# A change to a kernel

A Trainium2 kernel in Tile for eight cores. Each change is traced through the code before it is run; then its result is given, and at the end why.

## The inputs

From the reference program:

~~~python
kernel_name = 'mk_xattn_ffn_d1_seqx_r2_9a7529'
~~~

The reference program's inputs, by name, type and shape, before any split over the cores:

~~~text
x: bfloat16 [4, 1024, 512]
ctx_1024: bfloat16 [4, 1024, 512]
L0_ffn_weight: bfloat16 [512, 512]
~~~

## The kernel

This version passes the check below.

~~~python
import ml_dtypes
import numpy as np
import concourse.bass as bass
from concourse import mybir
from concourse.libnrt import logical_to_physical_core_id, get_dma_mask_from_physical, PhysicalAddress
BF = mybir.dt.bfloat16
F32 = mybir.dt.float32
ALU = mybir.AluOpType
ACTF = mybir.ActivationFunctionType
ET = mybir.EngineType
P = 128
D = 512
NJ = 4
OW = 64
LN_EPS = 1e-5
QOFF = 192.0
def input_shard_spec():
    return {
        "x": (("core_a", "core_b"), None, None),
        "ctx_1024": (("core_a", "core_b"), None, None),
        "L0_ffn_weight": (("core_a", "core_b", "hbm"), None),
    }
def _tables():
    h = np.array([[1.0]])
    while h.shape[0] < P:
        h = np.block([[h, h], [h, -h]])
    z = h.copy()
    z[:, 0] = 0.0
    return np.concatenate([z, h, z, -h, h, h, h, -h], 1).astype(ml_dtypes.bfloat16)
class _Chip:
    def __init__(self, arm):
        self.rank = arm.logical % 8
        self.base = arm.logical - self.rank
        self.arm = arm
    def to(self, rank):
        tgt = PhysicalAddress.from_phys(
            logical_to_physical_core_id(self.base + rank, self.arm.node_id_4), node_id=self.arm.node_id_4)
        return tgt, get_dma_mask_from_physical(self.arm.pa.phys, tgt.phys)
    def engines_from(self, rank):
        src = logical_to_physical_core_id(self.base + rank, self.arm.node_id_4)
        return bin(get_dma_mask_from_physical(src, self.arm.pa.phys)).count("1")
ARRIVE = [[(0, 2), (1,), (3,)], [(0,), (2,), (1,), (3,)], [(0,), (2,), (1,), (3,)], [(0,), (2,), (1,), (3,)]]
HALVED = (1, 2)
OWN = (0, 2)
AFTER = {(0, (3,)): 0, (2, (0,)): 1, (3, (0,)): 2}
SHARERS = (1, 2, 2, 1)
DVE_KE = ()
DVE_Q = {(0, 0), (0, 1), (1, 0), (2, 0), (3, 0)}
DVE_XE = ()
ROTATE = (0, 1, 2)
ROTATE2 = (1, 2)
ORDER = """
KT0a KE0a LS0a LS0b LQ0 LR0 XQ0 KT0b KE0b LS1a Q0a Q0b KT1a KE1a LQ1 WABS SC0_0 XK1 LR1 XQ1 SM0_0 SC1_0 KT3a WT
SE1_0 Q1a XN1 KT2a KE2a XK2 AT0_0 X10 BF0 WY KE3a WC WS LS2a LQ2 AT1_0 SC1_2 SM1_2 SC2_0 LR2 WTR XK3 WE XT0 XE0
SE2_0 Q2a AT1_2 SC2_4 WX X11 LS3a SQ0 XN2 SD0 SM2_4 HD0 SQ1 SD1 MX0 LQ3 XQ2 QM0 AT2_0 QZ0 AT2_4 SC3_0 SE3_0 BF1 X12
SC3_6 LR3 BG1 XT1 QT0 Q3a SC3_4 RF0 XE1 HD1 BF2 BG2 QE0 FF0 RF1 OS0 SE3_4 XT2 AT3_0 SQ2 SD2 XN3 MX1 QM1 RF2 OUT0
SM3_6 SHIP0 QZ1 QT1 XE2 HD2 QE1 AT3_4 AT3_6 MX2 QM2 QZ2 FF1 XQ3 X13a XT3a XE3a X13b XT3b OS1 OUT1a SHIP1a XE3b OUT1b
QT2 QE2 SHIP1b HD3a HD3b MX3a SQ3 MX3b SD3 RF3 MF3 FF2 QM3 QZ3a QT3a OS2 OUT2a OUT2b QZ3b SHIP2a SHIP2b QE3a QT3b
FF3q FF3p QE3b FF3a OS3 OUT3a SHIP3a FF3b OUT3b SHIP3b
"""
def kernel(tc, ins, outs):
    nc = tc.nc
    x, ctx, w, out = ins["x"], ins["ctx_1024"], ins["L0_ffn_weight"], outs[0]
    h_dram = nc.inline_tensor(_tables(), name="hadamard_table")
    def par(eng):
        return eng.snap(eng.partition_id() % 2)
    with (
        tc.tile_pool(name="const", bufs=1) as const,
        tc.tile_pool(name="psT", bufs=2, space=bass.MemoryType.PSUM) as psT,
        tc.tile_pool(name="psS", bufs=2, space=bass.MemoryType.PSUM) as psS,
        tc.tile_pool(name="psA", bufs=2, space=bass.MemoryType.PSUM) as psA,
        tc.tile_pool(name="psH", bufs=1, space=bass.MemoryType.PSUM) as psH,
        tc.tile_pool(name="psO", bufs=1, space=bass.MemoryType.PSUM) as psO,
    ):
        def buf(name, *shape, dt=BF, p=P):
            return const.tile([p, *shape], dt, name=name)
        J = range(NJ)
        recv = buf("recv", NJ, 8, D)
        eye2 = buf("eye2", 2, 2, P)
        eye = eye2[:, 0, 0, :]
        tri = buf("tri", 2, P)
        mask = buf("mask", 2, P)
        hm = buf("hm", 2, 2, 2, P)
        zero = buf("zero", D)
        w_nat = buf("w_nat", D, p=OW)
        w_mine = buf("w_mine", 4, OW)
        wT = buf("wT", 8, 4, OW)
        KT = buf("KT", 2 * NJ, 4, P)
        Q = buf("Q", 2 * NJ, D)
        xs = [buf(f"xs{j}", 1 if j else 2, D) for j in J]
        ks = [buf(f"ks{j}", 1 if j else 2, D) for j in J]
        xq = [buf(f"xq{j}", D) for j in J]
        scT = [buf(f"scT{j}", 2 * j + 2, P) for j in J]
        x1 = [buf(f"x1{j}", D) for j in J]
        x1T = [buf(f"x1T{j}", 2, 2, P) for j in J]
        y = [buf(f"y{j}", D) for j in J]
        qT = [buf(f"qT{j}", 4, P) for j in J]
        junk = [buf(f"junk{j}", D) for j in J]
        epsc = buf("epsc", 3, dt=F32)
        warm = buf("warm", 1, dt=F32)
        def sm(nm, *shape):
            return [buf(f"{nm}{j}", *shape, dt=F32) for j in J]
        st, mv, rs, rr = sm("st", 2, 6), sm("mv", 2, 2), sm("rs", 2), sm("rr", 3, 2)
        nm, ss, fl, rf, mx, am, qm, osc = (sm(n, 1) for n in ("nm", "ss", "fl", "rf", "mx", "am", "qm", "osc"))
        with tc.collective(replica_groups=[list(range(8))], shared_outs=[recv[:], wT[:], KT[:], Q[:]], sems=3 + sum(len(g) for g in ARRIVE) + len(HALVED)) as cc, \
                tc.manual_schedule(engines={ET.PE, ET.Activation, ET.DVE, ET.Pool, ET.SP}):
            w_sem, sent, p_sems = cc.sems[0], cc.sems[1], cc.sems[2:6]
            out_sems, n = [], 6
            for j in J:
                own = [g for g in ARRIVE[j] if (j, g) not in AFTER]
                out_sems.append({b: cc.sems[n + i] for i, g in enumerate(own) for b in g})
                out_sems[j].update({b: p_sems[AFTER[j, g]] for g in ARRIVE[j] if (j, g) in AFTER for b in g})
                n += len(own)
            upper_sems = dict(zip(HALVED, cc.sems[n:]))
            def rows(t, j):
                return t[0, 256 * j:256 * j + 256, :].rearrange("(i q) d -> i q d", q=2)
            nc.vector.memset(zero[:], 0.0)
            def WU(n):
                pz = psS.tile([P, D], F32, name="ps")
                for _ in range(n):
                    nc.tensor.matmul(pz[:], zero[:, 0:P], zero[:], start=True, stop=True)
            WU(4)
            p_pe = par(nc.tensor)
            WU(1)
            nc.vector.memset(epsc[:, 0:1], LN_EPS)
            nc.vector.memset(epsc[:, 1:2], LN_EPS * D * 1e-10)
            nc.vector.memset(warm[:], 1.0)
            nc.scalar.activation(warm[:], warm[:], ACTF.Sqrt)
            for q in range(2):
                for t, src in ((xs, x), (ks, ctx)):
                    nc.sync.dma_start(out=t[0][:, q, :], in_=rows(src, 0)[:, q, :])
            p_act, p_sp = par(nc.scalar), par(nc.sync)
            for eng, p, load in ((nc.scalar, p_act, ((ks, ctx, 1), (xs, x, 1))),
                                 (nc.sync, p_sp, ((ks, ctx, 2), (xs, x, 2), (ks, ctx, 3), (xs, x, 3)))):
                for t, src, j in load:
                    eng.dma_start(out=t[j][:], in_=rows(src, j)[:, bass.ds(p, 1), :])
                    if eng is nc.scalar and t is xs:
                        eng.dma_start(out=w_nat[:], in_=w[:, :])
            nc.sync.dma_start(out=hm[:], in_=h_dram[:, :].rearrange("p (a b c f) -> p a b c f", a=2, b=2, c=2))
            nc.gpsimd.memset(eye2[:], 1.0)
            nc.gpsimd.memset(eye2[:, 1, 1, :], -1.0)
            nc.gpsimd.affine_select(eye2[:], eye2[:], [[0, 4], [1, P]], ALU.is_equal, 0.0, base=0, channel_multiplier=-1)
            nc.gpsimd.memset(tri[:], 1.0)
            nc.gpsimd.affine_select(tri[:], tri[:], [[1, 2], [1, P]], ALU.is_gt, 0.0, base=0, channel_multiplier=-1)
            p_pool = par(nc.gpsimd)
            own_pool = bass.ds(p_pool, 1)
            nc.gpsimd.tensor_copy(mask[:, 0, :], tri[:, 1, :])
            nc.gpsimd.tensor_copy(mask[:, 1:2, :], tri[:, own_pool, :])
            live, got = {}, {}
            u1 = {j: buf(f"u{j}", D) for j in ROTATE}
            u2 = {j: buf(f"v{j}", D) for j in ROTATE2}
            mx2 = buf("mx2", 2, dt=F32)
            ws = buf("ws", 4, dt=F32, p=OW)
            wabs, wa, wb, wq = (buf(n, D, p=OW) for n in ("wabs", "wa", "wb", "wq"))
            def WABS():
                nc.scalar.activation(wabs[:], w_nat[:], ACTF.Abs, accum_out=ws[:, 0:1])
            def WT():
                v = nc.vector
                v.tensor_scalar(ws[:, 0:1], ws[:, 0:1], 1.0 / D, 1e-5, ALU.mult, ALU.max)
                v.reciprocal(ws[:, 1:2], ws[:, 0:1])
                v.tensor_scalar(ws[:, 2:3], ws[:, 0:1], 1.0 / 7.0, None, ALU.mult)
                v.tensor_scalar(ws[:, 3:4], ws[:, 0:1], -QOFF / 7.0, None, ALU.mult)
            def WY():
                nc.scalar.activation(wa[:], w_nat[:], ACTF.Copy, bias=QOFF, scale=ws[:, 1:2])
            def WC():
                nc.vector.tensor_scalar(wb[:], wa[:], QOFF + 1.0, QOFF - 1.0, ALU.min, ALU.max)
            def WS():
                nc.scalar.activation(wq[:], wb[:], ACTF.Identity, bias=ws[:, 3:4], scale=ws[:, 2:3])
            def WTR():
                live["w"] = pw = psT.tile([P, 4, OW], BF, name="pT")
                for c in range(4):
                    nc.tensor.transpose(pw[:, c, :], wq[:, c * P:(c + 1) * P], eye[0:OW, 0:OW])
            def WE():
                nc.scalar.copy(w_mine[:], live["w"][:])
            def WX():
                for arm in tc.SwitchCoreId([ET.Pool], n=256):
                    chip = _Chip(arm)
                    free, sends = 0xFFFF, []
                    for r in sorted(range(8), key=lambda r: bin(chip.to(r)[1]).count("1")):
                        tgt, m = chip.to(r)
                        mine = [e for e in range(16) if (m & free) >> e & 1][:2]
                        assert len(mine) == 2
                        em = sum(1 << e for e in mine)
                        free &= ~em
                        sends.append(bass.RemoteDMATransfer(
                            dma_engine_mask=em, srcs=[w_mine[:]],
                            dsts=[bass.Dst(wT[:, chip.rank, :, :], rid=tgt.rid, pnc=tgt.pnc, write_sem=w_sem.sem)]))
                    cc.remote_dma_fused(sends, local_sem=sent)
                cc.wait_inc(w_sem, 16, acquire=[wT[:]])
            def KTt(j, q):
                live["kt", j, q] = pk = psT.tile([P, 4, P], BF, name="pT")
                for c in range(4):
                    nc.tensor.transpose(pk[:, c, :], ks[j][:, q, c * P:(c + 1) * P], eye)
            def KE(j, q):
                pk = live["kt", j, q]
                if (j, q) in DVE_KE:
                    nc.vector.tensor_copy(KT[:, 2 * j + q, :, :], pk[:])
                else:
                    nc.scalar.copy(KT[:, 2 * j + q, :, :], pk[:])
            def mine(j):
                return 1 if j else 2
            def sibling(t, j, sem, also=()):
                for arm in tc.SwitchCoreId([ET.Pool], n=256):
                    chip = _Chip(arm)
                    tgt, m = chip.to(chip.rank ^ 1)
                    assert bin(m).count("1") == chip.engines_from(chip.rank ^ 1) == 16
                    cc.remote_dma(t[:, 2 * j + 1], t[:, 2 * j], remote_sem=p_sems[sem], local_sem=sent,
                                  pid=tgt.pnc, routing_id=tgt.rid, dma_engine_mask=m)
                got.setdefault(sem, []).append(t[:, 2 * j + 1])
                if len(got[sem]) == SHARERS[sem]:
                    cc.wait_inc(p_sems[sem], 16 * len(got[sem]), acquire=got[sem])
            def XK(j):
                sibling(KT, j, j - 1)
            def XN(j):
                sibling(Q, j, j)
            def LS(j, q):
                nc.vector.bn_stats(st[j][:, q, :], xs[j][:, q, :])
                nc.vector.bn_aggr(mv[j][:, q, :], st[j][:, q, :])
            def LQ(j):
                nc.scalar.activation(rs[j][:, 0:mine(j)], mv[j][:, 0:mine(j), 1], ACTF.Sqrt, bias=epsc[:, 0:1])
            def LR(j):
                v = slice(0, mine(j))
                nc.vector.reciprocal(rr[j][:, 0, v], rs[j][:, v])
                nc.vector.scalar_tensor_tensor(rr[j][:, 1, v], mv[j][:, v, 0], -1.0, rr[j][:, 0, v], ALU.mult, ALU.mult)
            def QA(j, q):
                e = nc.vector if (j, q) in DVE_Q else nc.gpsimd
                e.tensor_scalar(Q[:, 2 * j + q, :], xs[j][:, q, :], rr[j][:, 0, q:q + 1], rr[j][:, 1, q:q + 1],
                                ALU.mult, ALU.add)
            def XQ(j):
                v, own = slice(0, mine(j)), slice(0, 1) if j else own_pool
                nc.gpsimd.tensor_scalar(rr[j][:, 2, v], rr[j][:, 0, v], 1.0, None, ALU.add)
                nc.gpsimd.tensor_scalar(xq[j][:].rearrange("p (o d) -> p o d", o=1), xs[j][:, own, :],
                                        rr[j][:, 2, own], rr[j][:, 1, own], ALU.mult, ALU.add)
                nc.gpsimd.tensor_scalar(nm[j][:], mv[j][:, own, 0], -1.0, None, ALU.mult)
            def group(j, g):
                return 2 if j < 2 or g >= 4 else 4
            def block(j, i):
                return (0, 1, 2, 4, 3, 5, 6, 7)[i] if j == 3 else i
            def SC(j, g):
                m = group(j, g)
                live["s", j, g] = ps = psS.tile([P, m, P], F32, name="ps")
                for k in range(m):
                    for c in range(4):
                        rhs = KT[:, 2 * j, c, :] if j else KT[:, 0:2, c, :][:, bass.ds(p_pe, 1), :]
                        nc.tensor.matmul(ps[:, k, :], KT[:, block(j, g + k), c, :], rhs, start=(c == 0), stop=(c == 3))
            def SE(j, g):
                m = group(j, g)
                nc.scalar.copy(scT[j][:, g:g + m, :], live["s", j, g][:])
            def SM(j, g):
                nc.vector.tensor_tensor(scT[j][:, g:g + 2, :], live["s", j, g][:], mask[:], ALU.mult)
            def AT(j, g):
                nb = 2 * j + 2
                if g == 0:
                    live["a", j] = psA.tile([P, D], F32, name="pa")
                for b in range(g, g + group(j, g)):
                    nc.tensor.matmul(live["a", j][:], scT[j][:, b, :], Q[:, block(j, b), :], start=(b == 0), stop=(b == nb - 1))
            def X1(j):
                nc.vector.tensor_tensor(x1[j][:], live["a", j][:], xq[j][:], ALU.add)
            def SQ(j):
                nc.scalar.activation(junk[j][:], x1[j][:], ACTF.Square, bias=nm[j][:], accum_out=ss[j][:])
            def SD(j):
                nc.scalar.activation(fl[j][:], ss[j][:], ACTF.Sqrt, bias=epsc[:, 1:2], scale=1e-10)
            def butterfly(dst, src, dim):
                v = [t[:].rearrange("p (a c f) -> p a c f", a=2, c=2) for t in (dst, src)]
                sel = (lambda t, i: t[:, i, :, :]) if dim == 0 else (lambda t, i: t[:, :, i, :])
                for i, op in enumerate((ALU.add, ALU.subtract)):
                    nc.gpsimd.tensor_tensor(sel(v[0], i), sel(v[1], 0), sel(v[1], 1), op)
            def BFLY(j):
                butterfly(u1[j], x1[j], 0)
            def BFLY2(j):
                butterfly(u2[j], u1[j], 1)
            def XT(j):
                if j in u1:
                    u = u2.get(j, u1[j])
                    live["xt", j] = pt = psT.tile([P, 2, 2, P], BF, name="pT")
                    for b in range(2):
                        for a in range(2):
                            c = 2 * a + b
                            nc.tensor.transpose(pt[:, b, a, :], u[:, c * P:(c + 1) * P], eye)
                    return
                live["xt", j] = pt = psT.tile([P, 2, 2, P], F32, name="pT")
                for b in range(2):
                    for a in range(2):
                        c = 2 * a + b
                        nc.tensor.matmul(pt[:, b, :, :], x1[j][:, c * P:(c + 1) * P], eye2[:, a, :, :],
                                         start=(a == 0), stop=(a == 1))
            def XE(j):
                nc.scalar.copy(x1T[j][:], live["xt", j][:])
            def HD(j):
                live["h", j] = ph = psH.tile([P, 2, 2, P], F32, name="ph")
                for a in range(2):
                    for b in range(2):
                        if j in u2:
                            nc.tensor.matmul(ph[:, a, b, :], x1T[j][:, b, a, :], hm[:, a, b if a else 0, b if not a else 0, :],
                                             start=True, stop=True)
                            continue
                        nc.tensor.matmul(ph[:, a, :, :], x1T[j][:, b, a, :], hm[:, a, b, :, :],
                                         start=(b == 0), stop=(b == 1))
            def MX(j):
                nc.vector.tensor_reduce(mx[j][:], live["h", j][:].rearrange("p a c f -> p (a c f)"),
                                        mybir.AxisListType.X, ALU.max, apply_absolute_value=True)
            def QM(j):
                nc.vector.tensor_scalar(am[j][:], mx[j][:], fl[j][:], 1.0 / 7.0, ALU.max, ALU.mult)
                nc.vector.reciprocal(qm[j][:], am[j][:])
            def RF(j):
                nc.vector.reciprocal(rf[j][:], fl[j][:])
            def QZ(j):
                nc.scalar.activation(y[j][:], live["h", j][:].rearrange("p a c f -> p (a c f)"), ACTF.Copy,
                                     bias=QOFF, scale=qm[j][:])
            def OS(j):
                nc.gpsimd.tensor_scalar(osc[j][:], am[j][:], rf[j][:], 7.0 * 1e-5, ALU.mult, ALU.mult)
            def QT(j):
                live["qt", j] = py = psT.tile([P, 4, P], BF, name="pT")
                for c in range(4):
                    nc.tensor.transpose(py[:, c, :], y[j][:, c * P:(c + 1) * P], eye)
            def QE(j):
                nc.vector.tensor_scalar(qT[j][:], live["qt", j][:], -QOFF, 7.0, ALU.add, ALU.min)
            def FF(j, lo, hi):
                live["o", j, lo] = po = psO.tile([P, hi - lo, OW], F32, name="po")
                for c in range(4):
                    nc.tensor.matmul(po[:], qT[j][:, c, :], wT[:, lo:hi, c, :], start=(c == 0), stop=(c == 3))
            def FFh(part):
                lo = 0 if part in "pa" else 4
                if part in "pq":
                    live["o", 3, lo] = (psS if lo else psO).tile([P, 4, OW], F32, name="ps" if lo else "po")
                for c in (0, 1) if part in "pq" else (2, 3):
                    nc.tensor.matmul(live["o", 3, lo][:], qT[3][:, c, :], wT[:, lo:lo + 4, c, :],
                                     start=(c == 0), stop=(c == 3))
            def X1h(j, b):
                v = lambda t: t.rearrange("p (a c f) -> p a c f", a=2, c=2)[:, :, b, :]
                nc.vector.tensor_tensor(v(x1[j][:]), v(live["a", j][:]), v(xq[j][:]), ALU.add)
            def XTh(j, b):
                live["xt", j, b] = pt = psT.tile([P, 2, P], F32, name="pT")
                for a in range(2):
                    c = 2 * a + b
                    nc.tensor.matmul(pt[:], x1[j][:, c * P:(c + 1) * P], eye2[:, a, :, :], start=(a == 0), stop=(a == 1))
            def XEh(j, b):
                if b in DVE_XE:
                    nc.vector.tensor_copy(x1T[j][:, b, :, :], live["xt", j, b][:])
                else:
                    nc.scalar.copy(x1T[j][:, b, :, :], live["xt", j, b][:])
            def HDh(j, a):
                live["h", j, a] = ph = (psH, psS)[a].tile([P, 2, P], F32, name=("ph", "ps")[a])
                for b in range(2):
                    nc.tensor.matmul(ph[:], x1T[j][:, b, a, :], hm[:, a, b, :, :], start=(b == 0), stop=(b == 1))
            def MXh(j, a):
                nc.vector.tensor_reduce(mx2[:, a:a + 1], live["h", j, a][:].rearrange("p c f -> p (c f)"),
                                        mybir.AxisListType.X, ALU.max, apply_absolute_value=True)
            def MF3():
                nc.vector.tensor_scalar(mx[3][:], mx2[:, 0:1], fl[3][:], 1.0 / 7.0, ALU.max, ALU.mult)
            def QM3():
                nc.vector.tensor_scalar(am[3][:], mx2[:, 1:2], 1.0 / 7.0, mx[3][:], ALU.mult, ALU.max)
                nc.vector.reciprocal(qm[3][:], am[3][:])
            def QZh(j, a):
                ph = live["h", j, a][:].rearrange("p c f -> p (c f)")
                yh = y[j][:, 256 * a:256 * a + 256]
                if a:
                    nc.vector.tensor_scalar(yh, ph, qm[j][:], QOFF, ALU.mult, ALU.add)
                else:
                    nc.scalar.activation(yh, ph, ACTF.Copy, bias=QOFF, scale=qm[j][:])
            def QTh(j, a):
                live["qt", j, a] = py = psT.tile([P, 2, P], BF, name="pT")
                for c in range(2):
                    nc.tensor.transpose(py[:, c, :], y[j][:, (2 * a + c) * P:(2 * a + c + 1) * P], eye)
            def QEh(j, a):
                nc.vector.tensor_scalar(qT[j][:, 2 * a:2 * a + 2, :], live["qt", j, a][:], -QOFF, 7.0, ALU.add, ALU.min)
            def OUT(j, lo, hi):
                po = (live["o", j, lo][:] if j == 3 else live["o", j, 0][:, lo:hi, :]).rearrange("p r e -> p (r e)")
                s = slice(lo * OW, hi * OW)
                nc.vector.scalar_tensor_tensor(recv[:, j, 0, s], po, osc[j][:], x1[j][:, s], ALU.mult, ALU.add)
            own_slots = [w_mine[:]] + [t[:, 2 * j] for t in (KT, Q) for j in J[1:]]
            def SHIP(j, lo, hi):
                s = slice(lo * OW, hi * OW)
                for arm in tc.SwitchCoreId([ET.Pool], n=256):
                    chip = _Chip(arm)
                    if chip.rank == 0:
                        if j == 3 and lo:
                            cc.wait_inc(sent, 7 * 16, acquire_for_writing=own_slots, block_collective=True)
                        continue
                    tgt, m = chip.to(0)
                    second = j in HALVED and chip.rank == 5
                    cc.remote_dma(recv[:, j, chip.rank, s], recv[:, j, 0, s],
                                  remote_sem=upper_sems[j] if second else out_sems[j][chip.rank // 2], local_sem=sent,
                                  pid=tgt.pnc, routing_id=tgt.rid, dma_engine_mask=m)
                    if j == 3 and lo:
                        cc.wait_inc(sent, 7 * 16 + 7 * bin(m).count("1"), block_collective=True,
                                    acquire_for_writing=[recv[:, :, 0, :], *own_slots])
            def STORE():
                for arm in tc.SwitchCoreId([ET.Pool, ET.SP], n=256):
                    chip = _Chip(arm)
                    if chip.rank:
                        continue
                    inc = [chip.engines_from(r) if r else 0 for r in range(8)]
                    for j in J:
                        oj = out[:, 256 * j:256 * j + 256, :].rearrange("b (i q) d -> i b q d", q=2)
                        rj = recv[:, j, :, :].rearrange("p (b q) d -> p b q d", q=2)
                        if j in OWN:
                            nc.sync.dma_start(out=oj[:, 0, 0, :], in_=rj[:, 0, 0, :])
                        for g in ARRIVE[j]:
                            if j in HALVED and g == (2,):
                                for q in range(2):
                                    cc.wait_inc(upper_sems[j] if q else out_sems[j][2], 2 * inc[4 + q],
                                                acquire=[recv[:, j, 4 + q, :]])
                                    nc.sync.dma_start(out=oj[:, 2, q, :], in_=rj[:, 2, q, :])
                                continue
                            cc.wait_inc(out_sems[j][g[0]],
                                        (2 if j else 1) * sum(inc[2 * b] + inc[2 * b + 1] for b in g),
                                        acquire=[recv[:, j, max(1, 2 * b):2 * b + 2, :] for b in g])
                            for b in g:
                                q = slice(1, 2) if j in OWN and b == 0 else slice(0, 2)
                                nc.sync.dma_start(out=oj[:, b, q, :], in_=rj[:, b, q, :])
            q_of = {"a": 0, "b": 1}
            half = {"": (0, 8), "a": (0, 4), "b": (4, 8)}
            per_j = {"BF": BFLY, "BG": BFLY2, "LQ": LQ, "LR": LR, "XK": XK, "XN": XN, "XQ": XQ, "X1": X1, "SQ": SQ, "SD": SD, "XT": XT, "XE": XE, "HD": HD,
                     "MX": MX, "QM": QM, "RF": RF, "QZ": QZ, "OS": OS, "QT": QT, "QE": QE}
            per_q = {"KT": KTt, "KE": KE, "LS": LS, "Q": QA}
            per_g = {"SC": SC, "SE": SE, "SM": SM, "AT": AT}
            per_half = {"FF": FF, "OUT": OUT, "SHIP": SHIP}
            halves = {"X1": X1h, "XT": XTh, "XE": XEh, "HD": HDh, "MX": MXh, "QZ": QZh, "QT": QTh, "QE": QEh}
            last = {"MF": MF3, "QM": QM3}
            once = {"WABS": WABS, "WT": WT, "WY": WY, "WC": WC, "WS": WS, "WTR": WTR, "WE": WE, "WX": WX}
            for step in ORDER.split():
                if step[:2] == "WU":
                    WU(int(step[2:]))
                    continue
                if step in once:
                    once[step]()
                    continue
                k = next(i for i, c in enumerate(step) if c.isdigit() and not (step[:2] == "X1" and i == 1))
                op, j, rest = step[:k], int(step[k]), step[k + 1:]
                if step[:3] == "FF3":
                    FFh(rest)
                elif j == 3 and op in halves and rest:
                    halves[op](j, q_of[rest])
                elif j == 3 and op in last:
                    last[op]()
                elif op in per_j:
                    per_j[op](j)
                elif op in per_q:
                    per_q[op](j, q_of[rest])
                elif op in per_g:
                    per_g[op](j, int(rest[1:]))
                else:
                    per_half[op](j, *half[rest])
            STORE()
~~~

## The check

Each version is built for the chip and then run in the instruction-level simulator with its race detector on. The run must end, and the outputs must be finite and agree with the reference within bounds. A version can fail by a data race, a semaphore race, a deadlock, NaN or inf, wrong values, a read of memory that it has not written, or a refusal by the build. The simulator fills memory that was never written with NaN and refuses most reads of bytes that still belong to an earlier tile. Tile gives a tile its slot at its first write; tiles of one tag take their slots in the order in which the code first writes them, while other ready work may be reordered; a deadlock over slots is found when the kernel is built.

## Change 1, to the kernel above

~~~diff
--- before.py
+++ after.py
@@ -48,15 +48,15 @@
 DVE_Q = {(0, 0), (0, 1), (1, 0), (2, 0), (3, 0)}
 DVE_XE = ()
 ROTATE = (0, 1, 2)
-ROTATE2 = (1, 2)
+ROTATE2 = (2,)
 ORDER = """
-KT0a KE0a LS0a LS0b LQ0 LR0 XQ0 KT0b KE0b LS1a Q0a Q0b KT1a KE1a LQ1 WABS SC0_0 XK1 LR1 XQ1 SM0_0 SC1_0 KT3a WT
-SE1_0 Q1a XN1 KT2a KE2a XK2 AT0_0 X10 BF0 WY KE3a WC WS LS2a LQ2 AT1_0 SC1_2 SM1_2 SC2_0 LR2 WTR XK3 WE XT0 XE0
-SE2_0 Q2a AT1_2 SC2_4 WX X11 LS3a SQ0 XN2 SD0 SM2_4 HD0 SQ1 SD1 MX0 LQ3 XQ2 QM0 AT2_0 QZ0 AT2_4 SC3_0 SE3_0 BF1 X12
-SC3_6 LR3 BG1 XT1 QT0 Q3a SC3_4 RF0 XE1 HD1 BF2 BG2 QE0 FF0 RF1 OS0 SE3_4 XT2 AT3_0 SQ2 SD2 XN3 MX1 QM1 RF2 OUT0
-SM3_6 SHIP0 QZ1 QT1 XE2 HD2 QE1 AT3_4 AT3_6 MX2 QM2 QZ2 FF1 XQ3 X13a XT3a XE3a X13b XT3b OS1 OUT1a SHIP1a XE3b OUT1b
-QT2 QE2 SHIP1b HD3a HD3b MX3a SQ3 MX3b SD3 RF3 MF3 FF2 QM3 QZ3a QT3a OS2 OUT2a OUT2b QZ3b SHIP2a SHIP2b QE3a QT3b
-FF3q FF3p QE3b FF3a OS3 OUT3a SHIP3a FF3b OUT3b SHIP3b
+KT0a KE0a KT0b LS0a LS0b KE0b LQ0 KT1a KE1a SC0_0 KT2a XK1 LS1a WABS LR0 Q0b XQ0 Q0a SC1_0 SM0_0 KE2a LQ1 WT KT3a
+LR1 Q1a AT0_0 XK2 SE1_0 XQ1 AT1_0 SC1_2 XN1 SC2_0 WY WC X10 WS KE3a SM1_2 WTR BF0 WE SC3_0 LS2a LQ2 LS3a XT0 WX LR2
+Q2a AT1_2 X11 SE2_0 XN2 XE0 SQ0 SC2_4 SM2_4 XK3 HD0 MX0 BF1 AT2_0 SD0 RF0 SQ1 QM0 SE3_0 LQ3 QZ0 LR3 Q3a AT2_4 XT1
+XQ2 X12 SC3_4 SD1 XN3 QT0 QE0 SC3_6 XE1 HD1 SM3_6 MX1 QM1 FF0 OS0 OUT0 AT3_0 BF2 BG2 XT2 SE3_4 QZ1 QT1 XE2 AT3_4 HD2
+QE1 RF1 SHIP0 AT3_6 XQ3 MX2 FF1 SQ2 X13b SD2 QM2 OS1 QZ2 X13a OUT1a XT3b XE3b XT3a OUT1b QT2 XE3a QE2 RF2 SHIP1a
+HD3a MX3a HD3b SHIP1b MX3b SQ3 OS2 SD3 MF3 QM3 QZ3a FF2 OUT2a SHIP2a OUT2b QT3a QZ3b QT3b QE3a FF3q SHIP2b QE3b RF3
+FF3p FF3a OS3 OUT3a FF3b SHIP3a OUT3b SHIP3b
 """
 def kernel(tc, ins, outs):
     nc = tc.nc
~~~

### Trace

1. Hunks.
   - `ROTATE2 = (1, 2)` becomes `(2,)`. `u2` loses its tile `v1`, `XT(1)` reads `u1[1]` in its place, and `HD(1)` takes another branch. Buffers touched: `x1T1`, `hm`, and tag `ph` in pool `psH`.
   - `ORDER` is rewritten. It sets the per-engine order on PE, Activation, DVE and Pool under `manual_schedule`. It touches tags `pT` (2 slots), `ps` (2), `pa` (2), `ph` (1) and `po` (1), the semaphores `p_sems`, `w_sem`, `sent` and `out_sems`, and the place of every read against its write. `BG1` is gone.

2. Step set. Is any step lost or parsed differently? Counting by family:
   - SC: 0_0, 1_0, 1_2, 2_0, 2_4, 3_0, 3_4, 3_6. SE: 1_0, 2_0, 3_0, 3_4. SM: 0_0, 1_2, 2_4, 3_6.
   - AT: 0_0, 1_0, 1_2, 2_0, 2_4, 3_0, 3_4, 3_6.
   - Eight W steps, RF0-3, OS0-3, XK1-3, XN1-3, and all OUT and SHIP halves.
   
   Only `BG1` is missing, and `u2[1]` no longer exists, so nothing asks for it. `BG2` remains, after `BF2`.

3. `XT(1)` and `HD(1)`. `u = u2.get(j, u1[j])` gives `u1[1]`, written by `BF1`, which precedes `XT1`. `XE1` fills `x1T1`. `if j in u2` is now false, so HD runs `ph[:, a, :, :]` with `x1T[:, b, a, :]` and `hm[:, a, b, :, :]`, `start=(b == 0)`.
   - Is the algebra right? The first butterfly already combined dimension a. Chunk c = 2a+b lands at `[b, a]`. The table holds (z, h), (z, -h) for a=0 and (h, h), (h, -h) for a=1. Each a therefore adds b=0 and b=1 into c=0 and subtracts them into c=1, which is the butterfly that `BG1` did. The zeroed column lies only at a=0, c=0.
   - The old branch took `hm[0,0,b]` and `hm[1,b,0]`, the same z/h blocks without the sum. Values match, with one bf16 rounding fewer.
   - Does the second `start` in the bank hurt? The Trainium skill's PSUM page says `first_mm` clears bits, not data, over the bank. The a=0 group has ended before a=1 starts, so its sums stay. Closed.

4. Tag `pT`, two slots; it suffices that the last readers of the tile two before it, and of all earlier tiles, stand before each tile's first write. The sequence is KT0a, KT0b, KT1a, KT2a, KT3a, WTR, XT0, XT1, QT0, XT2, QT1, XT3b, XT3a, QT2, QT3a, QT3b.
   - First trips: KT1a follows KE0a; KT2a follows KE0b; KT3a follows KE1a; WTR follows KE2a; XT0 follows KE3a.
   - Middle: XT1 follows WE; QT0 follows XE0; XT2 follows XE1; QT1 follows QE0.
   - Last: XT3b follows XE2; XT3a follows QE1; QT2 follows XE3b; QT3a follows XE3a; QT3b follows QE2.
   
   No slot waits on a later step.

5. Tag `ps`. After the WU tiles, which have no reader: SC0_0, SC1_0, SC1_2, SC2_0, SC3_0, SC2_4, SC3_4, SC3_6, HD3b, FF3q. SM0_0 stands before SC1_2, SE1_0 before SC2_0, SM1_2 before SC3_0, SE2_0 before SC2_4, SE3_0 before SC3_4, SM2_4 before SC3_6, SE3_4 before HD3b and SM3_6 before FF3q. Holds.

6. The other tags.
   - `pa`: AT2_0 follows X10, and AT3_0 follows X11.
   - `ph`: HD1 follows QZ0, HD2 follows QZ1, HD3a follows QZ2.
   - `po`: FF1 follows OUT0, FF2 follows OUT1b, FF3p follows OUT2b.
   
   Groups left open across steps (AT1, AT2, AT3, FF3q beside FF3p) sit in separate tiles, each in its own bank. Closed.

7. Acquired data. Does a read come before its `cc.wait_inc`? The wait stands in the second sharer, and the sharers swapped: `p_sems[1]` now waits at XN1 (XK2 is earlier), `p_sems[2]` at XK3 (XN2 is earlier), each for 32.
   - `KT[:,3]` is acquired at XK1; its first reader is SC1_2, later.
   - `Q[:,3]` and `KT[:,5]` are acquired at XN1; the readers AT1_2 and SC2_4 are later. SC2_0 precedes some other steps but reads blocks 0..3 and, as rhs, `KT[:,4]` only.
   - SC3_0 is early. Its blocks are 0, 1, 2, 4 with rhs `KT[:,6]`; KE2a and KE3a precede it and no block 5 is touched.
   - `Q[:,5]` and `KT[:,7]` are acquired at XK3; AT2_4 and SC3_6 come after.
   - `Q[:,7]` is acquired at XN3; AT3_6 comes after.
   - `wT` is acquired at WX, well ahead of FF0.

8. Reused semaphores. Can a SHIP increment reach core 0 before its earlier wait on the same semaphore?
   - `AFTER` sends SHIP0 of ranks 6 and 7 to `p_sems[0]`. They need FF0, hence `wT` from core 0, sent in WX. Core 0's Pool passes XK1's wait before WX.
   - Rank 1's SHIP2 uses `p_sems[1]`. Core 0 waits it at XN1, still before WX.
   - Rank 1's SHIP3 uses `p_sems[2]`. Core 0 now waits it at XK3, after WX, so WX does not order it. SHIP3 follows rank 1's XN3 wait on `p_sems[3]`, which only core 0's XN3 raises, and core 0 issues XN3 after XK3's wait. Ordered.
   
   For `sent`, six sibling sends and WX make 7·16 before SHIP3b, as its wait expects.

9. Local producers, by chain.
   - LS→LQ→LR→Q holds for all j (LS3a, LQ3, LR3, Q3a). XQ precedes X1 and SQ, with XQ2 directly before X12 and XQ3 before X13b, and `nm` comes from XQ.
   - WABS, WT, WY, WC, WS, WTR, WE, WX stand in order.
   - SD1 precedes QM1; SD2 precedes QM2; SD3 precedes MF3, then QM3.
   - RF0 precedes OS0, RF1 OS1, RF2 OS2, RF3 OS3; each OS precedes its OUT and each OUT its SHIP.
   - The third band runs b before a: X13b writes chunks 1 and 3, which XT3b reads; X13a writes 0 and 2 before XT3a. Both XE halves precede HD3a.
   - QZ3a precedes QT3a and QZ3b precedes QT3b. QE3a precedes FF3q, and QE3b precedes FF3a and FF3b.

10. Cross-core deadlock. All cores run the same Pool order XK1, XK2, XN1, WX, XN2, XK3, XN3, each sending before its wait. Does a send need Pool work from behind a wait? XK1 needs KE1a, and XN1 needs Q1a on DVE, behind SM0_0, whose mask is built before the list. WX needs WE, whose chain runs on Activation, DVE and PE; X10 on DVE needs XQ0, which Pool runs before XN1's wait. Every dependency points backwards in one common list, so no cycle forms.

11. Weighing. No fault was met. The riskiest change is the moved waits on `p_sems[1]` and `p_sems[2]`. They close because XN1 precedes AT1_2 and SC2_4, XK3 precedes AT2_4 and SC3_6, and XK3 precedes XN3. The HD1 branch closes on the `hm` blocks. The version should pass; what doubt remains is in the race checks.

Verdict before the run: it passes the check (chance of passing: 90 in 100).

### Result

The version failed with a semaphore race.

~~~text
concourse.bass_interp.WorkerRaceCondition: Worker process crashed during simulation: 1 (exit code 1)
Worker 1 raised bass_rust.SemaphoreRace: core 1 (I-3552) increments semaphore 105:collective_4_88 from 32 to 48 and is ordered neither after PE's earlier waits for it nor after every update those waits counted: on hardware it may be what one of them saw instead.
~~~

## Trying a fix

The message shows a remote increment, 32 to 48, unordered with PE's waits; likely rank 1's SHIP3a on core 0's `p_sems[2]`. That slot counts 32 for `Q[:,5]` and `KT[:,7]`, and `AFTER` reuses it. `cc.wait_inc` at XK3 holds no Pool, so step 8 is wrong: PE waits at AT2_4. SHIP3a follows core 0's XN3 through rank 1's AT3_6, but XN3 needs only Q3a. The new `ORDER` puts Q3a before AT2_4; formerly Q3a followed X12, which reads AT2_4's sum. The repair must order XN3 after AT2_4, so Q3a goes behind X12 again, keeping the shared slot. `p_sems[0]` holds through SC1_2, WTR, WE and WX; `p_sems[1]` through AT1_2, X11, Q3a and XN3.

~~~diff
--- before.py
+++ after.py
@@ -53,6 +53,6 @@
 KT0a KE0a KT0b LS0a LS0b KE0b LQ0 KT1a KE1a SC0_0 KT2a XK1 LS1a WABS LR0 Q0b XQ0 Q0a SC1_0 SM0_0 KE2a LQ1 WT KT3a
 LR1 Q1a AT0_0 XK2 SE1_0 XQ1 AT1_0 SC1_2 XN1 SC2_0 WY WC X10 WS KE3a SM1_2 WTR BF0 WE SC3_0 LS2a LQ2 LS3a XT0 WX LR2
-Q2a AT1_2 X11 SE2_0 XN2 XE0 SQ0 SC2_4 SM2_4 XK3 HD0 MX0 BF1 AT2_0 SD0 RF0 SQ1 QM0 SE3_0 LQ3 QZ0 LR3 Q3a AT2_4 XT1
-XQ2 X12 SC3_4 SD1 XN3 QT0 QE0 SC3_6 XE1 HD1 SM3_6 MX1 QM1 FF0 OS0 OUT0 AT3_0 BF2 BG2 XT2 SE3_4 QZ1 QT1 XE2 AT3_4 HD2
+Q2a AT1_2 X11 SE2_0 XN2 XE0 SQ0 SC2_4 SM2_4 XK3 HD0 MX0 BF1 AT2_0 SD0 RF0 SQ1 QM0 SE3_0 LQ3 QZ0 LR3 AT2_4 XT1
+XQ2 X12 Q3a SC3_4 SD1 XN3 QT0 QE0 SC3_6 XE1 HD1 SM3_6 MX1 QM1 FF0 OS0 OUT0 AT3_0 BF2 BG2 XT2 SE3_4 QZ1 QT1 XE2 AT3_4 HD2
 QE1 RF1 SHIP0 AT3_6 XQ3 MX2 FF1 SQ2 X13b SD2 QM2 OS1 QZ2 X13a OUT1a XT3b XE3b XT3a OUT1b QT2 XE3a QE2 RF2 SHIP1a
 HD3a MX3a HD3b SHIP1b MX3b SQ3 OS2 SD3 MF3 QM3 QZ3a FF2 OUT2a SHIP2a OUT2b QT3a QZ3b QT3b QE3a FF3q SHIP2b QE3b RF3
~~~

DVE now runs X12 before Q3a, so core 0's XN3 follows AT2_4's wait, and rank 1's SHIP3a follows XN3. Q3a still precedes XN3 and AT3_6. X12 needs XQ2 and the sibling's XN2 and XK3, all sent before XN3, so no cycle forms. Tile counts and slots stay the same. The remaining risk is another unordered increment that this one hid; the chains for the other reused slots close. Chance of passing: 91 in 100.

The patched version passed the check.

The run bears out that placing `Q3a` behind `X12` gives the missing order, so the patch cures the fault; it was not run on a chip. The message does not name the slot in the kernel's terms, but core 1 reuses only core 0's `p_sems[1]` and `p_sems[2]`. The first was already ordered through X11 before Q3a, and the moved Q3a adds order only behind AT2_4's wait, so the slot is `p_sems[2]`. The rest of the change stays. Given up is the freedom of Q3a, and so of XN3's send, to go ahead while AT2_4's sum is awaited. A separate semaphore for rank 1's SHIP3, in place of its `AFTER` entry and with one more in `sems=`, would mend it too (not run).

## Why change 1 failed

A further increment of a slot is safe when it is ordered after the wait, or after the increments which that wait counted. Without `block_collective=True` the wait made in `sibling` belongs, on each engine, to the first instruction that uses an acquired buffer, not to the `cc.wait_inc` line. Before the change DVE's queue order gave the first kind of order. The second is absent: rank 1 does not learn before SHIP3a that its earlier sends landed.

On a chip no harm is shown, and only the checker objects: SHIP3a comes long after those sends in rank 1's pipeline. That is timing, not a guarantee (not run).

The trace in hindsight. Step 8 closed the case with "core 0 issues XN3 after XK3's wait. Ordered." Here only `block_collective=True` would make such a wait a Pool wait at its own line, and `sibling` passes none. The real wait is PE's, and a list position alone orders nothing across engines: in the failing order X12 stands before XN3, yet XN3 does not depend on it.

The same assumption spoils two other arguments whose conclusions stand. For `p_sems[0]` the link is PE's SC1_2 before WTR. For `p_sems[1]` "still before WX" is false, since WTR and WX do not wait for AT1_2; X11 before Q3a orders it, in the failing and in the patched version. Step 10 also reasons from Pool waits that do not exist, and step 11 repeats "XK3 precedes XN3" as a closing line.

To carry over. When a reorder touches a semaphore that a peer reuses later, find the engine instruction that really waits (here, on each engine, the first use of an acquired buffer) and follow data or queue order from it to the send that releases the peer. Failing that, show that the peer's new increment is ordered after every increment that the wait counted. A non-blocking `cc.wait_inc` earlier in Pool's order is no link in that chain.
